# Tensor engine's attention prologue: the waits before the first projections of each half are split and moved

A Trainium2 kernel in raw Bass, reviewed for correctness before it was run.

## The reference

~~~python
import numpy as np
import jax
import jax.numpy as jnp
def _softmax(x, axis=-1):
    return jax.nn.softmax(x, axis=axis)
def _gelu(x):
    return jax.nn.gelu(x, approximate=True)
def _silu(x):
    return jax.nn.silu(x)
def _sigmoid(x):
    return jax.nn.sigmoid(x)
def _layernorm(x, axis=-1, eps=1e-05):
    m = jnp.mean(x, axis=axis, keepdims=True)
    v = jnp.var(x, axis=axis, keepdims=True)
    return (x - m) / jnp.sqrt(v + eps)
def _scatter_add(tgt, idx, src, axis=0):
    return tgt.at[idx].add(src)
def _segment_sum(src, seg, n):
    return jax.ops.segment_sum(src, seg, n)
kernel_name = 'mk_macaron_d1_jaxref_r8_0da64a'
def setup_inputs(seed: int=0):
    np.random.seed(seed)
    _w = jnp.asarray
    def _L0_attn_setup():
        import jax, jax.numpy as jnp
        import numpy as np
        BATCH, SEQ, D_EMBED, N_HEADS, D_HEAD = (1, 256, 128, 16, 64)
        MASK_VAL = 10000000000.0
        key = jax.random.key(seed)
        ks = jax.random.split(key, 5)
        s = 1.0 / np.sqrt(D_EMBED).astype(np.float32)
        return {'x': jax.random.normal(ks[0], (BATCH, SEQ, D_EMBED), jnp.float32), 'W_Q': jax.random.normal(ks[1], (N_HEADS, D_HEAD, D_EMBED), jnp.float32) * s, 'W_K': jax.random.normal(ks[2], (N_HEADS, D_HEAD, D_EMBED), jnp.float32) * s, 'W_V': jax.random.normal(ks[3], (N_HEADS, D_HEAD, D_EMBED), jnp.float32) * s, 'W_O': jax.random.normal(ks[4], (N_HEADS, D_EMBED, D_HEAD), jnp.float32) * s}
    _L0_attn_in = _L0_attn_setup()
    def _L0_ffn_setup():
        import jax, jax.numpy as jnp
        import numpy as np
        NEG_INF = jnp.float32(-1000000000.0)
        def _router(x, Wr, br, top_k=2):
            logits = jnp.einsum('bsd,de->bse', x, Wr) + br
            _, top_idx = jax.lax.top_k(logits, top_k)
            num_experts = logits.shape[-1]
            mask = jnp.any(top_idx[..., None] == jnp.arange(num_experts), axis=-2)
            sparse_logits = jnp.where(mask, logits, NEG_INF)
            weights = jax.nn.softmax(sparse_logits, axis=-1)
            return (weights, top_idx, mask)
        key = jax.random.key(seed)
        ks = jax.random.split(key, 8)
        B, S, D, E, H = (4, 256, 128, 8, 512)
        sd = 1.0 / np.sqrt(D)
        sh = 1.0 / np.sqrt(H)
        x = jax.random.normal(ks[0], (B, S, D), dtype=jnp.float32)
        Wr = jax.random.normal(ks[1], (D, E), dtype=jnp.float32) * sd
        br = jnp.zeros((E,), dtype=jnp.float32)
        W1 = jax.random.normal(ks[2], (E, D, H), dtype=jnp.float32) * sd
        b1 = jnp.zeros((E, H), dtype=jnp.float32)
        W2 = jax.random.normal(ks[3], (E, H, D), dtype=jnp.float32) * sh
        b2 = jnp.zeros((E, D), dtype=jnp.float32)
        return {'x': x, 'Wr': Wr, 'br': br, 'W1': W1, 'b1': b1, 'W2': W2, 'b2': b2}
    _L0_ffn_in = _L0_ffn_setup()
    _d = {'L0_attn_x': _L0_attn_in['x'], 'L0_attn_W_Q': _L0_attn_in['W_Q'], 'L0_attn_W_K': _L0_attn_in['W_K'], 'L0_attn_W_V': _L0_attn_in['W_V'], 'L0_attn_W_O': _L0_attn_in['W_O'], 'L0_ffn_Wr': _L0_ffn_in['Wr'], 'L0_ffn_br': _L0_ffn_in['br'], 'L0_ffn_W1': _L0_ffn_in['W1'], 'L0_ffn_b1': _L0_ffn_in['b1'], 'L0_ffn_W2': _L0_ffn_in['W2'], 'L0_ffn_b2': _L0_ffn_in['b2']}
    _x0 = _d['L0_attn_x']
    _d['L0_attn_x'] = jax.random.normal(jax.random.fold_in(jax.random.key(seed), 1), (8, 512, 128), dtype=_x0.dtype)
    del _x0
    return _d
def reference(L0_attn_x, L0_attn_W_Q, L0_attn_W_K, L0_attn_W_V, L0_attn_W_O, L0_ffn_Wr, L0_ffn_br, L0_ffn_W1, L0_ffn_b1, L0_ffn_W2, L0_ffn_b2):
    def _L0_attn_ref(x, W_Q, W_K, W_V, W_O):
        import jax, jax.numpy as jnp
        import numpy as np
        BATCH, SEQ, D_EMBED, N_HEADS, D_HEAD = (1, 256, 128, 16, 64)
        MASK_VAL = 10000000000.0
        q = jnp.einsum('ahe,bce->bach', W_Q, x)
        k = jnp.einsum('ahe,bce->bach', W_K, x)
        v = jnp.einsum('ahe,bce->bach', W_V, x)
        n = x.shape[1]
        scores = jnp.einsum('bach,baCh->bacC', k, q)
        causal = jnp.tril(jnp.ones((n, n), dtype=bool))
        masked = jnp.where(causal, scores, jnp.float32(-MASK_VAL))
        attn = jax.nn.softmax(masked / np.float32(np.sqrt(D_HEAD)), axis=-1)
        z = jnp.einsum('bacC,baCh->bach', attn, v)
        out = jnp.einsum('aeh,bach->bce', W_O, z)
        return out
    def _L0_ffn_ref(x, Wr, br, W1, b1, W2, b2):
        import jax, jax.numpy as jnp
        import numpy as np
        NEG_INF = jnp.float32(-1000000000.0)
        def _router(x, Wr, br, top_k=2):
            logits = jnp.einsum('bsd,de->bse', x, Wr) + br
            _, top_idx = jax.lax.top_k(logits, top_k)
            num_experts = logits.shape[-1]
            mask = jnp.any(top_idx[..., None] == jnp.arange(num_experts), axis=-2)
            sparse_logits = jnp.where(mask, logits, NEG_INF)
            weights = jax.nn.softmax(sparse_logits, axis=-1)
            return (weights, top_idx, mask)
        weights, top_idx, mask = _router(x, Wr, br, top_k=2)
        num_experts = W1.shape[0]
        out = jnp.zeros_like(x)
        for e in range(num_experts):
            h = jax.nn.relu(jnp.einsum('bsd,dh->bsh', x, W1[e]) + b1[e])
            y = jnp.einsum('bsh,hd->bsd', h, W2[e]) + b2[e]
            w = weights[:, :, e] * mask[:, :, e].astype(x.dtype)
            out = out + y * w[:, :, None]
        return out
    x = L0_attn_x
    x = x + 0.5 * _L0_ffn_ref(_layernorm(x, axis=-1), L0_ffn_Wr, L0_ffn_br, L0_ffn_W1, L0_ffn_b1, L0_ffn_W2, L0_ffn_b2)
    x = x + _L0_attn_ref(_layernorm(x, axis=-1), L0_attn_W_Q, L0_attn_W_K, L0_attn_W_V, L0_attn_W_O)
    x = x + 0.5 * _L0_ffn_ref(_layernorm(x, axis=-1), L0_ffn_Wr, L0_ffn_br, L0_ffn_W1, L0_ffn_b1, L0_ffn_W2, L0_ffn_b2)
    return x
_drawn_inputs = setup_inputs
def setup_inputs(seed=0):
    import zlib
    import numpy as np
    out = dict(_drawn_inputs(seed))
    spreads = {'L0_ffn_br': (0.0, 0.1), 'L0_ffn_b1': (0.0, 0.1), 'L0_ffn_b2': (0.0, 0.1)}
    factors = {}
    for name, (base, spread) in spreads.items():
        noise = np.random.default_rng([zlib.crc32(name.encode()), seed]).standard_normal(out[name].shape)
        drawn = base * np.exp(spread * noise) if base else spread * noise
        out[name] = jnp.asarray(drawn.astype(out[name].dtype))
    for name, factor in factors.items():
        out[name] = (out[name] * factor).astype(out[name].dtype)
    return out
~~~

## The kernel before

This version passed the check below.

Parts that the change does not touch are left out, as marked.

~~~python
import concourse.bass as bass
from concourse import mybir
from contextlib import ExitStack
def macaron_block_kernel(
    nc: bass.Bass,
    x: bass.AP,
    w_q: bass.AP,
    w_k: bass.AP,
    w_v: bass.AP,
    w_o: bass.AP,
    w_r: bass.AP,
    b_r: bass.AP,
    w_1: bass.AP,
    b_1: bass.AP,
    w_2: bass.AP,
    b_2: bass.AP,
    out: bass.AP,
):
    fp32 = mybir.dt.float32
    fp32r = mybir.dt.float32r
    bf16 = mybir.dt.bfloat16
    ALU = mybir.AluOpType
    ACT = mybir.ActivationFunctionType
    AX = mybir.AxisListType
    P = 128
    BATCH, SEQ, D = x.shape
    HEADS, DH, _ = w_q.shape
    TILES = BATCH * SEQ // P
    QT = SEQ // P
    PAIRS = HEADS // 2
    STEPS = BATCH * PAIRS
    EXPERTS, _, HIDDEN = w_1.shape
    CHUNKS = HIDDEN // P
    GROUPS = 2
    GB = BATCH // GROUPS
    GT = GB * QT
    TOP = 2
    UNROLL = 4
    SLOT_TILES = -(-((GT * P * TOP + EXPERTS * (P - 1)) // P) // UNROLL) * UNROLL
    assert (SLOT_TILES // UNROLL - 2) * UNROLL == TOP * GT
    assert STEPS // GROUPS == TOP * GT
    RING = 4
    INSTANCES = 2 * GROUPS
    SCALE = float(DH) ** -0.5
    EPS = 1e-5
    MASKED = -1e10
# ... lines 47 to 49 left out
    with ctx:
        def sb(name, shape, dt=fp32):
            return ctx.enter_context(nc.sbuf_tensor(name, shape, dt))
        def sem(name):
            return ctx.enter_context(nc.semaphore(name))
# ... lines 55 to 140 left out
        inv_dram = nc.dram_tensor("inv_dram", [2, 2, P, QT], fp32).ap()
        x_slots = [nc.dram_tensor(f"x_slots{q}", [SLOT_TILES * P, D], fp32).ap() for q in range(GROUPS)]
        y_slots = [nc.dram_tensor(f"y_slots{q}", [SLOT_TILES * P, D], fp32).ap() for q in range(GROUPS)]
        bank = [ctx.enter_context(nc.psum_tensor(f"bank{i}", [P, 512], fp32)) for i in range(8)]
# ... lines 145 to 155 left out
        tr_ps = sem("tr_ps")
        tr_taken = sem("tr_taken")
        xnt_done = sem("xnt_done")
        w1_hi_ready = sem("w1_hi_ready")
# ... lines 160 to 168 left out
        counts_ready = sem("counts_ready")
        logits_taken = sem("logits_taken")
        places_ps = sem("places_ps")
        places_taken = sem("places_taken")
# ... lines 173 to 242 left out
        def seq_of(i, half):
            return i // PAIRS - half * GB
        def pair_of(i):
            return i % PAIRS
        ZERO_FILLS = SLOT_TILES // 8
        S_BANK, J_BANK, T_BANK, ZO_BANK = bank[0:3], bank[3:5], bank[5:7], bank[7]
        S_USE, S_COL, S_USES = [0, 0, 1, 2], [0, 2 * P, 0, 0], 3
        def score_tile(t, columns):
            return S_BANK[S_USE[t]][:, S_COL[t] + columns.start:S_COL[t] + columns.stop]
        R_BANKS = [bank[6], bank[5]]
        block = ctx.enter_context(nc.Block())
        @block.sync
        def _(sp):
# ... lines 256 to 284 left out
            def attention_io(half):
# ... lines 286 to 303 left out
                sp.wait_ge(kq_lo_ready, HEADS // 4)
                sp.wait_ge(xnt_done, GB * half + 1)
                if half > 0:
                    sp.wait_ge(logits_ps, GB * (GROUPS + 1))
                stage(half * STEPS // GROUPS, 0)
                stage(half * STEPS // GROUPS + 1, 1)
                sp.wait_ge(xnt_done, GB * (half + 1))
                attention_steps(sp, half, step)
            sp.wait_ge(wt_ps, 5)
# ... lines 313 to 320 left out
            slots_io(3)
            parts = [slice(0, GT)] + [slice(GT + b * QT, GT + (b + 1) * QT) for b in range(GB)]
            for tiles in parts:
                sp.wait_ge(combined, TOP * (GROUPS * GT + tiles.stop))
# ... lines 325 to 381 left out
        def _(act):
# ... lines 383 to 398 left out
            def take_for_router(f, l, banks=bank[6:8]):
                for g in range(GB):
                    act.wait_ge(tr_ps, GB * l + g + 1)
                    wait(act, logits_ps, GB * f + g - 1)
                    act.activation(xt_r[g % 2], banks[g % 2][:, :], ACT.Copy).then_inc(tr_taken, 1)
            def take_gates(f):
                act.wait_ge(delta_ready, f + 1)
                act.activation(top[3][:, :], top[2][:, :], ACT.Exp).then_inc(exp_delta, 1)
            def take_for_attention(l):
                for g in range(GB):
                    act.wait_ge(tr_ps, GB * l + g + 1)
                    cols = slice(g * SEQ, (g + 1) * SEQ)
                    act.activation(xn_hi[:, cols], bank[6 + g % 2][:, :], ACT.Copy)
# ... lines 412 to 478 left out
            def transposed(i, h):
# ... lines 480 to 482 left out
                act.activation(probs_t[h][:, 0, :], T_BANK[h % 2][:, :], ACT.Copy).then_inc(pt_act, 1)
            def attention(half):
                start = half * STEPS // GROUPS
                take_g(start, 0, 0)
# ... lines 487 to 510 left out
            take_for_attention(2)
            attention(0)
            take_for_router(2, 3)
            take_for_attention(4)
            attention(1)
            experts(2)
            experts(3)
        @block.vector
        def _(dve):
# ... lines 520 to 583 left out
            def normalise(q, buffer, split_after=None):
# ... lines 585 to 593 left out
                def split_block(g):
                    cols = slice(g * SEQ, (g + 1) * SEQ)
                    dve.wait_ge(xnt_done, split_after + g + 1)
                    dve.tensor_tensor(xn_lo[:, cols], bank[6 + g % 2][:, :], xn_hi[:, cols].bitcast(fp32),
                                      ALU.subtract).then_inc(tr_taken, 1)
                for b in range(GB):
                    yield from normalise_block(b)
                    if split_after is not None and b > 0:
                        split_block(b - 1)
                if split_after is not None:
                    split_block(GB - 1)
            def layer_norm(q, buffer, split_after=None):
                yield from statistics(slice(q * GT, (q + 1) * GT))
# ... lines 607 to 612 left out
            def take_logits(f, logits=bank[5]):
                dve.wait_ge(logits_ps, GB * (f + 1))
                dve.tensor_tensor(scratch[f][0][0], logits[:, 0:GT * EXPERTS].rearrange("p (t e) -> p t e", e=EXPERTS),
                                  per_expert(br_bc[:, :]), ALU.add).then_inc(logits_taken, 1)
            def choose(f):
                logit, a, b, hot1, hot2, _ = scratch[f][0]
                m1, k1, delta, _ = top
                dve.wait_ge(logits_taken, f + 1)
                def hottest(values, largest, hot):
                    link(dve.tensor_reduce(largest, values, AX.X, ALU.max))
# ... lines 623 to 758 left out
            def combine(f, t, k, ring, use):
                q = f % GROUPS
                dve.wait_ge(gathered[f][ring], 16 * use)
                if k > 0:
                    dve.wait_ge(combined, f * TOP * GT + TOP * t + k)
                tokens = tile_of(q * GB, t)
                dve.scalar_tensor_tensor(
                    out=tokens, in0=yg[ring], scalar=gate[q][:, bass.ds(t, 1), k], in1=tokens,
# ... lines 767 to 811 left out
            def add_out(i, half):
# ... lines 813 to 815 left out
                dve.tensor_tensor(tokens, ZO_BANK[:, :].rearrange("p (t d) -> p t d", t=QT), tokens,
                                  ALU.add).then_inc(o_added, 1)
            def attention(half, combining=None):
                start = half * STEPS // GROUPS
                take_g(start, 0, 0)
# ... lines 821 to 828 left out
                def step(i, par, first, last):
                    nonlocal work
                    if half == 0 and isinstance(i, int) and i == STEPS // GROUPS - 2:
                        dve.wait_ge(o_added, (GB - 1) * PAIRS)
                        dve.wait_ge(combined, TOP * (TILES - 1))
                        work = measure([*range(GT - QT), *range(GT, TILES - 1)])
# ... lines 835 to 887 left out
            finish(normalise(0, 1, split_after=0))
            attention(0, combining=1)
            dve.wait_ge(combined, TOP * GT * 2)
            dve.wait_ge(o_added, STEPS // 2)
            finish(statistics(slice(0, TILES), rest=[*range(GT - QT, GT), TILES - 1]))
            finish(normalise(0, 0))
            finish(normalise(1, 1, split_after=GB))
            take_logits(2)
            attention(1)
            dve.wait_ge(o_added, STEPS)
            experts(2)
            experts(3, combining=2)
            combine_all(3)
        @block.tensor
        def _(pe):
            def transpose_tokens(l, buffer, banks=bank[6:8]):
                for g in range(GB):
                    pe.wait_ge(xn_ready, GB * l + g + 1)
                    wait(pe, tr_taken, GB * l + g - 1)
                    for t in range(QT):
                        ins = pe.transpose(banks[g % 2][:, t * P:(t + 1) * P], xn_all[buffer][:, g * QT + t, :],
                                           ident[:, :])
                    ins.then_inc(tr_ps, 1)
                    yield g
            def route(f, l, out=bank[5], banks=bank[6:8]):
                q = f % GROUPS
                def logits(g):
                    pe.wait_ge(tr_taken, GB * l + g + 1)
                    for t in range(QT):
                        at = (g * QT + t) * EXPERTS
                        ins = pe.matmul(out[:, at:at + EXPERTS], xt_r[g % 2][:, t * P:(t + 1) * P], wr_sb[:, :],
                                        start=True, stop=True)
                    ins.then_inc(logits_ps, 1)
                for g in transpose_tokens(l, q, banks):
                    if g > 0:
                        logits(g - 1)
                logits(GB - 1)
            def count(f, counts):
                pe.wait_ge(counts_ready, f + 1)
                width = GT * EXPERTS
                pe.matmul(counts[:, 0:width], before_bf[:, :], count_bf[:, :], start=True, stop=False)
                for t in range(1, GT):
                    pe.matmul(counts[:, t * EXPERTS:width], ones_bf[:, :], count_bf[:, 0:width - t * EXPERTS],
                              start=False, stop=(t == GT - 1))
                for t in range(GT):
                    ins = pe.matmul(counts[:, width:width + EXPERTS], ones_bf[:, :],
                                    count_bf[:, t * EXPERTS:(t + 1) * EXPERTS], start=(t == 0), stop=(t == GT - 1))
                ins.then_inc(places_ps, 1)
            def prepare_weights():
                pe.wait_ge(w_loaded, 80)
                for n in range(HEADS // 4):
                    wait(pe, kq_lo_ready, n - 1)
                    for a in range(4):
                        ins = pe.matmul(bank[n % 2][:, a * D:(a + 1) * D], wk_nat[:, 4 * n + a, :],
                                        wq_nat[:, 4 * n + a, :], start=True, stop=True)
                    ins.then_inc(kq_ps, 1)
                for n in range(4):
                    wait(pe, wt_ready, n - 1)
                    for a in range(4):
                        j = 4 * (n % 2) + a
                        src = wv_nat[:, j, :] if n < 2 else wo_nat[:, 2 * j:2 * j + 2, :].rearrange("e a h -> e (a h)")
                        ins = pe.transpose(bank[2 + n % 2][:, a * P:(a + 1) * P], src, ident[:, :])
                    ins.then_inc(wt_ps, 1)
                rows = EXPERTS * CHUNKS
                pe.transpose(bank[4][:, 0:rows], b1_nat, ident[0:rows, 0:rows]).then_inc(wt_ps, 1)
            def experts(f):
                q = f % GROUPS
                pe.wait_ge(routed, f + 1)
                pe.wait_ge(tr_taken, GB * 2)
                def transpose_x(n, u):
                    c = f * SLOT_TILES + n
                    pe.wait_ge(xg_loaded[u % 4], 16 * (f * SLOT_TILES // 4 + n // 4 + 1))
                    wait(pe, xg_lo_ready, c - 1)
                    pe.transpose(bank[u % 2][:, 0:P], xg[u % 4], ident[:, :]).then_inc(xgt_ps, 1)
                def up(n, u, e):
                    c = f * SLOT_TILES + n
                    cols = bass.ds(e * HIDDEN, HIDDEN)
                    pe.wait_ge(xg_lo_ready, c + 1)
                    wait(pe, up_ready, c - 1)
                    dst = bank[2 + u % 2][:, :]
                    pe.matmul(dst, xg_lo[u % 2][:, :], w1_hi[:, cols], start=True, stop=False)
                    pe.matmul(dst, xg_hi[u % 2][:, :], w1_lo[:, cols], start=False, stop=False)
                    pe.matmul(dst, xg_hi[u % 2][:, :], w1_hi[:, cols], start=False, stop=True).then_inc(up_ps, 1)
                def transpose_h(n, u):
                    c = f * SLOT_TILES + n
                    pe.wait_ge(up_ready, c + 1)
                    wait(pe, ht_ready, c - 1)
                    for k in range(CHUNKS):
                        ins = pe.transpose(bank[4 + u % 2][:, k * P:(k + 1) * P], h_sb[u % 2][:, k * P:(k + 1) * P],
                                           ident[:, :])
                    ins.then_inc(ht_ps, 1)
                def down(n, u, e):
                    c = f * SLOT_TILES + n
                    pe.wait_ge(ht_ready, c + 1)
                    wait(pe, y_ready, c - 1)
                    for k in range(CHUNKS):
                        ins = pe.matmul(bank[6 + u % 2][:, 0:P], h_t[u % 2][:, k, :],
                                        w2_sb[:, bass.ds(e * (CHUNKS * D) + k * D, D)],
                                        start=(k == 0), stop=(k == CHUNKS - 1))
                    ins.then_inc(y_ps, 1)
                transpose_x(0, 0)
                def turn(m):
                    first = isinstance(m, int) and m == 0
                    e = experts_of(mybir.EngineType.PE, q, 0 if first else UNROLL * m - 2,
                                   UNROLL if first else UNROLL + 2)
                    e = [None, None, *e] if first else e
                    for u in range(UNROLL):
                        n = UNROLL * m + u
                        if not (isinstance(m, int) and n + 1 >= SLOT_TILES):
                            if f == GROUPS and isinstance(m, int) and n == 2 * UNROLL:
                                pe.wait_ge(logits_taken, f + 2)
                            if f == GROUPS and isinstance(m, int) and n == 3 * UNROLL:
                                pe.wait_ge(places_taken, f + 2)
                            transpose_x(n + 1, u + 1)
                        up(n, u, e[u + 2])
                        if not (isinstance(m, int) and n < 1):
                            transpose_h(n - 1, u + 3)
                        if not (isinstance(m, int) and n < 2):
                            down(n - 2, u + 2, e[u])
                    if isinstance(m, int) and m == SLOT_TILES // UNROLL - 1:
                        transpose_h(SLOT_TILES - 1, 3)
                        down(SLOT_TILES - 2, 2, e[UNROLL])
                        down(SLOT_TILES - 1, 3, e[UNROLL + 1])
                def between(part):
                    done = f * SLOT_TILES + (2 + part) * UNROLL
                    pe.wait_ge(xg_lo_ready, done)
                    if part == 0:
                        pe.wait_ge(y_ready, done - 3)
                        pe.wait_ge(ht_ready, done - 2)
                        route(f + 1, 5, bank[1], R_BANKS)
                    else:
                        count(f + 1, bank[1])
                slot_tiles(pe, f, turn, between)
            def project_g(i, par, h, half):
                cols = bass.ds(seq_of(i, half) * SEQ, SEQ)
                if h == 0:
                    pe.wait_ge(staged[par], 32 * (i // 2 + 1))
                    wait(pe, g_lo_ready, 2 * i)
                else:
                    wait(pe, v_ready, i)
                dst = J_BANK[(3 * par + h) % 2][:, :]
                pe.matmul(dst, kq_st[par][:, h, 1, :], xn_hi[:, cols], start=True, stop=False)
                pe.matmul(dst, kq_st[par][:, h, 0, :], xn_lo[:, cols], start=False, stop=False)
                pe.matmul(dst, kq_st[par][:, h, 0, :], xn_hi[:, cols], start=False, stop=True).then_inc(g_ps, 1)
            def project_v(i, par):
                pe.wait_ge(g_lo_ready, 2 * i + 1)
                dst = J_BANK[(3 * par + 2) % 2]
                for k in range(QT):
                    ins = pe.matmul(dst[:, k * P:(k + 1) * P], xn_st[par][:, k * P:(k + 1) * P],
                                    wv_t[:, bass.ds(pair_of(i) * P, P)], start=True, stop=True)
                ins.then_inc(v_ps, 1)
            def scores(i, h, par, tiles, half):
                head = 2 * i + h
                for t in tiles:
                    if t == 0:
                        pe.wait_ge(g_lo_ready, head + 1)
                    if t != 1:
                        wait(pe, exp_done, QT * (head - 1) + max(t + 1, 2))
                    cols = bass.ds(seq_of(i, half) * SEQ, (t + 1) * P)
                    q = slice(t * P, (t + 1) * P)
                    dst = score_tile(t, slice(0, (t + 1) * P))
                    if t == 0:
                        pe.matmul(dst, g_whole[par][h], xn_t[:, cols], start=True, stop=False)
                    else:
                        pe.matmul(dst, g_lo[par][:, h, q], xn_hi[:, cols], start=True, stop=False)
                        pe.matmul(dst, g_hi[par][:, h, q], xn_lo[:, cols], start=False, stop=False)
                        pe.matmul(dst, g_hi[par][:, h, q], xn_hi[:, cols], start=False, stop=False)
                    ins = pe.matmul(score_tile(t, q), ident_bf[:, :], causal_bf[:, :], start=False, stop=True)
                    if t > 0:
                        ins.then_inc(s_ps, 1)
            def transposes(i, h, use):
                head = 2 * i + h
                src = probs[h]
                dst = T_BANK[(h + use) % 2]
                if use == 0:
                    pe.wait_ge(exp_done, QT * (head + 1))
                    wait(pe, pt_dve, 2 * head - 1)
                    for t in range(QT):
                        ins = pe.transpose(dst[:, t * P:(t + 1) * P], src[:, t, 0:P], ident[:, :])
                if use == 1:
                    wait(pe, pt_dve, 2 * head)
                    for t in range(1, QT):
                        ins = pe.transpose(dst[:, (t - 1) * P:t * P], src[:, t, P:2 * P], ident[:, :])
                if use == 2:
                    pe.wait_ge(pt_act, head + 1)
                    pe.transpose(dst[:, 0:P], src[:, 2, 2 * P:3 * P], ident[:, :])
                    pe.transpose(dst[:, P:2 * P], src[:, 3, 2 * P:3 * P], ident[:, :])
                    ins = pe.transpose(dst[:, 2 * P:3 * P], src[:, 3, 3 * P:4 * P], ident[:, :])
                ins.then_inc(pt_ps, 1)
            def attend(i, par):
                pe.wait_ge(v_ready, i + 1)
                pe.wait_ge(pt_act, 2 * i + 2)
                wait(pe, o_added, i)
                for k in range(QT):
                    if k in (1, 2):
                        pe.wait_ge(pt_dve, 4 * i + 2 + k)
                    for h in range(2):
                        m = slice(h * DH, (h + 1) * DH)
                        ins = pe.matmul(ZO_BANK[m, k * P:SEQ], v_sb[par][:, k, m], probs_t[h][:, k, k * P:SEQ],
                                        start=(k == 0), stop=(k == QT - 1))
                ins.then_inc(z_ps, 1)
            def project_out(i):
                pe.wait_ge(z_ready, i + 1)
                for t in range(QT):
                    ins = pe.matmul(ZO_BANK[:, t * D:(t + 1) * D], z_sb[:, t * P:(t + 1) * P],
                                    wo_t[:, bass.ds(pair_of(i) * D, D)], start=True, stop=True)
                ins.then_inc(o_ps, 1)
            def attention(half):
                start = half * STEPS // GROUPS
                project_g(start, 0, 0, half)
                project_g(start, 0, 1, half)
                project_v(start, 0)
                def step(i, par, first, last):
                    scores(i, 0, par, [0, 1, 2], half)
                    if half > 0 and isinstance(i, int) and i == start + 2:
                        pe.wait_ge(places_taken, GROUPS + half)
                    if not first:
                        transposes(i - 1, 1, 0)
                    scores(i, 0, par, [3], half)
                    if not first:
                        transposes(i - 1, 1, 1)
                    if not last:
                        project_g(i + 1, 1 - par, 0, half)
                    if not first:
                        transposes(i - 1, 1, 2)
                    if not last:
                        project_g(i + 1, 1 - par, 1, half)
                    if not first:
                        attend(i - 1, 1 - par)
                    scores(i, 1, par, [0, 1, 2], half)
                    transposes(i, 0, 0)
                    scores(i, 1, par, [3], half)
                    transposes(i, 0, 1)
                    if not last:
                        project_v(i + 1, 1 - par)
                    transposes(i, 0, 2)
                    if not first:
                        project_out(i - 1)
                    if last:
                        for use in range(3):
                            transposes(i, 1, use)
                        attend(i, par)
                        project_out(i)
                def between():
                    pe.wait_ge(pt_dve, 4 * (start + 1) + 1)
                    count(GROUPS + half - 1, T_BANK[1])
                attention_steps(pe, half, step, between)
            pe.wait_ge(const_ready, 2)
            pe.wait_ge(router_w_loaded, 32)
            route(0, 0)
            count(0, bank[5])
            prepare_weights()
            route(1, 1)
            count(1, bank[5])
            pe.wait_ge(wt_ready, 5)
            pe.wait_ge(kq_lo_ready, HEADS // 4)
            pe.wait_ge(w1_lo_ready, 4)
            pe.wait_ge(w2_loaded, 32)
            experts(0)
            experts(1)
            for _ in transpose_tokens(2, 1):
                pass
            pe.wait_ge(tr_taken, GB * 3)
            attention(0)
            route(2, 3)
            for _ in transpose_tokens(4, 1):
                pass
            pe.wait_ge(tr_taken, GB * 5)
            pe.wait_ge(logits_taken, 3)
            attention(1)
            experts(2)
            experts(3)
_INS = ["L0_attn_x", "L0_attn_W_Q", "L0_attn_W_K", "L0_attn_W_V", "L0_attn_W_O", "L0_ffn_Wr", "L0_ffn_br",
        "L0_ffn_W1", "L0_ffn_b1", "L0_ffn_W2", "L0_ffn_b2"]
_OUTS = [((8, 512, 128), "float32")]
def kernel(**inputs):
    import numpy as _np
    import concourse.bacc as _bacc
    from concourse import mybir as _mybir
    from concourse.bass_utils import run_bass_kernel_spmd as _run
    nc = _bacc.Bacc("TRN2", target_bir_lowering=False, num_devices=1)
    arrays, args = {}, []
    for name in _INS:
        a = _np.ascontiguousarray(inputs[name])
        arrays[f"in_{name}_dram"] = a
        args.append(nc.dram_tensor(f"in_{name}_dram", a.shape, _mybir.dt.from_np(a.dtype), kind="ExternalInput").ap())
    for i, (shape, dtype) in enumerate(_OUTS):
        dt = _mybir.dt.from_np(_np.dtype(dtype))
        args.append(nc.dram_tensor(f"out_{i}_dram", shape, dt, kind="ExternalOutput").ap())
    macaron_block_kernel(nc, *args)
    r = _run(nc, [arrays], core_ids=[0])
    return r.results[0]["out_0_dram"]
~~~

## The change

The change puts the tensor engine's first K-Q and V projections of each attention half behind a wait for the first sequence of normalised activations to be split, instead of a wait for all four sequences. The wait for the remaining sequences, and the wait for the router's logits to leave their PSUM bank, move behind these projections and ahead of the first scores. `attention` takes the expected `tr_taken` total as a parameter, so both halves share the same prologue. The aim is to overlap the first projections with the tail of the high/low split.

~~~diff
--- before.py
+++ after.py
@@ -1091,13 +1091,16 @@
                 for t in range(QT):
                     ins = pe.matmul(ZO_BANK[:, t * D:(t + 1) * D], z_sb[:, t * P:(t + 1) * P],
                                     wo_t[:, bass.ds(pair_of(i) * D, D)], start=True, stop=True)
                 ins.then_inc(o_ps, 1)
-            def attention(half):
+            def attention(half, taken):
                 start = half * STEPS // GROUPS
+                pe.wait_ge(tr_taken, taken - GB + 1)
                 project_g(start, 0, 0, half)
                 project_g(start, 0, 1, half)
                 project_v(start, 0)
+                pe.wait_ge(tr_taken, taken)
+                pe.wait_ge(logits_taken, GROUPS + half)
                 def step(i, par, first, last):
                     scores(i, 0, par, [0, 1, 2], half)
                     if half > 0 and isinstance(i, int) and i == start + 2:
                         pe.wait_ge(places_taken, GROUPS + half)
@@ -1146,16 +1149,13 @@
             experts(0)
             experts(1)
             for _ in transpose_tokens(2, 1):
                 pass
-            pe.wait_ge(tr_taken, GB * 3)
-            attention(0)
+            attention(0, GB * 3)
             route(2, 3)
             for _ in transpose_tokens(4, 1):
                 pass
-            pe.wait_ge(tr_taken, GB * 5)
-            pe.wait_ge(logits_taken, 3)
-            attention(1)
+            attention(1, GB * 5)
             experts(2)
             experts(3)
 _INS = ["L0_attn_x", "L0_attn_W_Q", "L0_attn_W_K", "L0_attn_W_V", "L0_attn_W_O", "L0_ffn_Wr", "L0_ffn_br",
         "L0_ffn_W1", "L0_ffn_b1", "L0_ffn_W2", "L0_ffn_b2"]
~~~

## The check

The check is the build for the chip, then a run in the instruction-level simulator with its race detector on. The run must end, and the outputs must be finite and agree with the reference within bounds. The ways it can end:

A. it passes
B. a data race: two accesses to the same memory (SBUF, PSUM or DRAM) that nothing orders, a PSUM bank conflict among them
C. a semaphore race: a wait that different increments can meet, or an increment or clear that is not ordered with a wait and can change what the wait sees
D. deadlock or hang: instructions wait on each other for ever, whether the build finds the cycle, the simulator stops, or the run times out
E. NaN or inf turns up in an output or on the way
F. wrong values: finite, but they differ from the reference by more than the check allows
G. a read of memory that was never written or still holds another tile's data, or an access out of bounds
H. the build refuses the kernel: no space, an operand or instruction that the hardware rules do not allow, or a check of the builder such as low-precision accumulation
I. the chip stops the program with an error

## The review, before the run

Sizes: BATCH 8, GROUPS 2, GB 4, PAIRS 8, STEPS 64. `start` is 0 for half 0 and 32 for half 1.

**`tr_taken` counts.** Each layer index `l` adds GB increments. ACT makes them in `take_for_router` for l = 0, 1, 3 and 5, and DVE makes them in `split_block` for l = 2 and 4. Before attention(0) the count is 8, and the first split brings it to 9. The new wait `taken - GB + 1` is 12 - 4 + 1 = 9. For half 1 it is 20 - 4 + 1 = 17, the first split of l = 4.

ACT and DVE increments do not mix. `split_block` waits on `xnt_done`, which ACT raises only after its earlier router takes. `transpose_tokens` also waits `GB * l + g - 1`, so PE has already seen 10 or 18 when it enters `attention`.

**Operands of the early projections.** `seq_of(0, 0)` and `seq_of(32, 1)` are both 0, and both arguments are Python integers. `cols` is therefore a static slice of columns 0 to 511. ACT wrote that part of `xn_hi` before `xnt_done`, and DVE wrote that part of `xn_lo` with the increment PE waits on. Later splits write columns from 512 up, so the bytes are disjoint.

`kq_st` and `xn_st` are still guarded by `pe.wait_ge(staged[par], 32 * (i // 2 + 1))`. SP already started this staging at `xnt_done` `GB * half + 1`. The extra `logits_ps` wait for half 1 is also unchanged.

**PSUM banks.** The three early projections use bank 3, bank 4, then bank 3 again. The transposes still being drained are in banks 6 and 7, and the router logits are in bank 5. The Trainium skill's PSUM page makes a collision a matter of the same bank and quadrant, and none is shared here.

- Half 0: experts(1) last used bank 3 for `up` and bank 4 for `transpose_h`. PE has waited on `up_ready` and `ht_ready` for the last tiles inside experts(1).
- Half 1: step 31 has par 1. Bank 3 last held its second g, covered by `g_lo_ready` 64. Bank 4 last held its v, covered by `v_ready` 32. The projection for h = 0 waits for the former and h = 1 for the latter.
- `project_v(start, 0)` reuses bank 3 after `g_lo_ready` `2 * i + 1`.

Banks 5, 6 and 7 are first touched inside `step`, after both moved waits.

**`logits_taken`.** Half 0 waits for 2, which `take_logits` for f = 0 and f = 1 has supplied before experts(0) and experts(1) can run. Half 1 waits for 3, as before. DVE calls `take_logits(2)` before `attention(1)`, and it needs only `logits_ps` 12, which `route(2, 3)` has already issued.

**Deadlock.** `project_v` waits for `g_lo_ready`, which needs the take_g calls. ACT and DVE reach those only after all takes and splits. Those need only the four transposes, all issued by PE before `attention`. SP needs `xnt_done` 1 or 5 to stage. No cycle exists.

**Least trusted place.** Part of the SBUF layout is not shown. The new overlap is ACT writing its share of g for the first pair while DVE still splits sequences 2 and 3, or runs `take_logits(2)`. Aliasing with `xn_all` would be harmless to the transposes, because `g_ps` follows every transpose in PE order. `scratch[2]` holds logits used by `choose(2)`, whose counts PE consumes during attention(1), so it cannot share bytes with g. `xn_lo`, `xn_hi` and `tokens` stay live throughout attention. V evacuation follows `g_lo_ready`, hence all the splits. Old g buffers were read by PE earlier in its own order.

**Scores.** `scores`, which read all sequences and `xn_t`, come after the full `tr_taken` wait. Exp, probability transposes and `attend` follow them.

**Other.** Both callers pass the new argument. No shape, dtype or accumulation flag changes, so the arithmetic is identical.

Chances: A 93%, B 3%, C 1%, D 1%, E 0.3%, F 0.7%, G 0.5%, H 0.3%, I 0.2%.

Forecast: A

## The result

The version passed the check.

## Which parts matter

Each of these was run through the same check:

- the change without its part at lines 1100 to 1100 (from `def step(i, par, first, last):`) of the kernel before: passed the check

## Why

The change lets three matmul groups run ahead of waits that used to stand before them. It holds because those groups touch only data and banks that are already settled.

**First sequence only.** `seq_of(i, half)` is `i // PAIRS - half * GB`. For `start` 0 and 32 it gives 0, so both `project_g` calls read columns 0 to SEQ of `xn_hi` and `xn_lo`. `split_block(g)` writes `xn_lo[:, cols]` with `cols = slice(g * SEQ, (g + 1) * SEQ)`, so the splits still running write later columns.

The new wait `pe.wait_ge(tr_taken, taken - GB + 1)` asks for 9 and 17, the first split of l = 2 and l = 4. The last trip of `transpose_tokens` already calls `wait(pe, tr_taken, GB * l + g - 1)` with 10 and 18. If that helper is a plain `wait_ge`, the first new wait adds nothing. A version without it was not run.

**Banks.** `J_BANK` is `bank[3:5]`. The early groups therefore write banks 3, 4 and 3, while the undrained transposes sit in banks 6 and 7 and the logits in bank 5. In half 0 the last expert use of banks 3 and 4 is covered by PE's waits on `up_ready` and `ht_ready`. In half 1 their last use, for step 31, is covered by `wait(pe, g_lo_ready, 2 * i)` and `wait(pe, v_ready, i)`, with i = 32.

**The two moved waits.** The run with a part left out decides this place. Without the insertion in front of `def step`, which is `pe.wait_ge(tr_taken, taken)` and `pe.wait_ge(logits_taken, GROUPS + half)`, the kernel still passed. Under this check, something else therefore orders each score after the split of the columns it reads, and banks 5, 6 and 7 after the logits and transposes in them are read.

The printed code offers a path. `project_v` waits for `g_lo_ready` `2 * i + 1`, and `scores` waits for `head + 1` at t == 0. On DVE, `finish(normalise(1, 1, split_after=GB))` and `take_logits(2)` come before `attention(1)`, which opens with `take_g`; half 0 has the same order of splits and `take_g`. If the increments of `g_lo_ready` come from DVE's `take_g`, or depend on it, they come after every split and after the logits read. The lines that raise `g_lo_ready` are left out, so this is an inference.

**No deadlock.** In PE's code the four transpose groups of `transpose_tokens` come first, then `attention`. In the printed lines, ACT's `take_for_attention` and DVE's splits need no PE instruction later than those transposes, and `take_g` follows them. When PE stands at `project_v`, nothing it waits for needs a later PE instruction.

**Small slips that would matter (none run).**
- Moving the first `scores` above both `project_v`'s and its own wait on `g_lo_ready` could read g before this step's values are written. Its columns are those of the first sequence, which the early wait already covers.
- Giving the early projections a bank from `bank[5:8]` could meet logits (half 1) or transposes not yet drained.
- Starting a half on a sequence other than the first would make the early wait of 9 or 17 too small on its own.
- Moving DVE's opening `take_g` calls ahead of the last splits would take this apparent second ordering away from the first increments of `g_lo_ready`. The two moved waits would then have to be taken as necessary unless another path is found.

The runs show neither how much time is gained nor whether the early wait is needed.

## On a chip

The pass says nothing of the overlap gained on a chip. The moved waits make the order explicit through semaphores. The version without them would, if the inference above holds, lean partly on DVE program order. Neither version was run on a chip.

## The review in hindsight

The forecast was right. Two steps decided it. The first was that `seq_of(0, 0)` and `seq_of(32, 1)` are both 0, so of `xn_hi` and `xn_lo` the early projections read only the first sequence's columns. The second was that their banks 3 and 4 are apart from banks 5, 6 and 7.

One omission is small. The review says "Banks 5, 6 and 7 are first touched inside `step`, after both moved waits", which is true, and rests the later safety on those waits. The run without them passed, so they are not the only cover. The review had the material: under deadlock it noted that the take_g calls come "only after all takes and splits", and `project_v` waits on their result. It used this to rule out a cycle, and again for the V evacuation, and did not say that it probably makes the moved waits redundant under this check.

Likewise, it noted that PE "has already seen 10 or 18" without saying that the new waits for 9 and 17 are then already met.

## What to carry to other kernels

When work is hoisted above a wait, list the exact columns and banks that work touches, and check that the producers still running write others. Then look for a second path that orders the rest, such as a later wait on a result its producer makes only after the earlier job. Here the kernel passed with the two moved waits left out, so a wait's presence does not show that it carries the order. That pass came from the simulator and does not show that the waits can be deleted on a chip.
